# A change to a kernel

A Trainium2 kernel in raw Bass. Each change is traced through the code before it is run; then its result is given, and at the end why.

## The inputs

The reference program's inputs, by name, type and shape:

~~~text
L0_attn_x: float32 [4, 512, 128]
L0_attn_w_qkv: float32 [384, 128]
L0_attn_w_o: float32 [128, 128]
L0_ffn_Wqkv: float32 [6, 128, 3072]
L0_ffn_q_scale: float32 [6, 64]
L0_ffn_k_scale: float32 [6, 64]
L0_ffn_Wo: float32 [6, 1024, 128]
L0_ffn_ln_g: float32 [6, 128]
L0_ffn_ln_b: float32 [6, 128]
L0_ffn_W1: float32 [6, 128, 682]
L0_ffn_b1: float32 [6, 682]
L0_ffn_W2: float32 [6, 341, 128]
L0_ffn_b2: float32 [6, 128]
~~~

## The kernel

This version passes the check below. Parts that the changes do not touch are left out, as marked.

~~~python
from contextlib import ExitStack
import concourse.bass as bass
import numpy as np
from concourse import mybir
F32 = mybir.dt.float32
BF16 = mybir.dt.bfloat16
F32R = mybir.dt.float32r
ALU = mybir.AluOpType
ACT = mybir.ActivationFunctionType
AX_X = mybir.AxisListType.X
P = 128
SEQS, SEQ = 4, 512
TPS = SEQ // P
DEPTH = 6
PASSES = 2
HEADS, DH = 16, 64
INNER = HEADS * DH
HALF = INNER // 2
UH = HEADS // 2
PAIRS = UH // 2
WIN = 32
WPT = P // WIN
KEYS = 2 * WIN
HID = int(P * 4 * 2 / 3)
CHUNKS = [(c, min(P, HID - c)) for c in range(0, HID, P)]
NCH = len(CHUNKS)
UPS = 2 * TPS
# ... lines 28 to 34 stand in the diff
ONE, DMA_ONE = 1, 16
BLOCKS = 6
HS = SEQ // 2
MEAN_AT, VAR_AT, SPREAD_AT, NORM_AT, GATED_AT, DOWN_AT, ADD_AT = 3, 4, 5, 6, 7, 8, 9
TAIL = UPS + 2
def rotary_base():
    half = np.arange(0, DH, 2, dtype=np.float32)
    inv_freq = (1.0 / np.float32(10000.0) ** (half / np.float32(DH))).astype(np.float32)
# ... lines 43 to 45 left out
    base = (half + 0.4 * DH) / (1.4 * DH)
    power = (t - SEQ // 2) / (WIN // 2)
# ... lines 48 to 57 left out
def score_mask():
    ws, hp, q, first, g, key = np.meshgrid(
        np.arange(2), np.arange(2), np.arange(WIN), np.arange(2), np.arange(2), np.arange(KEYS), indexing="ij")
# ... lines 61 to 64 left out
def build(nc, x, w_qkv, w_o, Wqkv, Wo, W1, W2, scales_dram, vecs_dram, rot_dram, mask_dram, ident_dram, out):
    ctx = ExitStack()
    with ctx:
        def sb(name, shape, dt=F32):
            return ctx.enter_context(nc.sbuf_tensor(name, shape, dt))
        def sem(name):
            return ctx.enter_context(nc.semaphore(name))
        ident = sb("ident", [P, P])
# ... lines 73 to 75 left out
        minus_half = sb("minus_half", [P, UH * 2])
        mask = sb("mask", [P, 2, 2 * KEYS], BF16)
        rot_base = sb("rot_base", [P, TPS, 2, 2, DH])
        rot = [sb(f"rot{i}", [P, TPS, 2, 2, DH]) for i in range(2)]
        scales = sb("scales", [P, DEPTH, 2, DH])
        vecs = sb("vecs", [P, DEPTH, 3 + 2 * NCH])
# ... lines 82 to 88 stand in the diff
        w2 = sb("w2", [P, NCH, P])
        x0 = sb("x0", [P, SEQS, SEQ])
        xa = sb("xa", [P, SEQS, SEQ])
# ... lines 92 to 94 left out
        sq = sb("sq", [P, 2 * UH, DH])
        rotated = sb("rotated", [P, 4, 2, UH, DH])
# ... lines 97 to 101 left out
        ss = [sb(f"ss{h}", [P, 2 * UH]) for h in range(2)]
        ss_raw = sb("ss_raw", [P, 2 * UH])
        ss_log = sb("ss_log", [P, 2 * UH])
        guess = [sb(f"guess{h}", [P, 2 * UH]) for h in range(2)]
        three = sb("three", [P, 2 * UH])
        residue = sb("residue", [P, 2 * UH])
# ... lines 108 to 122 stand in the diff
        fn_hi = sb("fn_hi", [P, SEQ], F32R)
        fn_lo = sb("fn_lo", [P, SEQ], F32R)
        var = sb("var", [P, TPS])
# ... lines 126 to 136 left out
        tr0, tr1, s_ps, f_ps = (ctx.enter_context(nc.psum_tensor(n, [P, 512], F32)) for n in ("tr0", "tr1", "s_ps", "f_ps"))
        o_ps = ctx.enter_context(nc.psum_tensor("o_ps", [P, 2, 512], F32))
# ... lines 139 to 143 left out
        zeros_ready = sem("zeros_ready")
# ... lines 145 to 148 left out
        wo_in = sem("wo_in")
# ... lines 150 to 156 left out
        w1_split = sem("w1_split")
        xs_in = sem("xs_in")
        xs_hi_ready = sem("xs_hi_ready")
        xs_split = sem("xs_split")
        qk_ready = sem("qk_ready")
        v_ready = sem("v_ready")
        sq_ready = sem("sq_ready")
        summed = sem("summed")
# ... lines 165 to 167 left out
        ss_ready = sem("ss_ready")
        rot_parts = sem("rot_parts")
        rot_added = sem("rot_added")
        rn_ready = sem("rn_ready")
        qkn_ready = sem("qkn_ready")
        qtp_ready = sem("qtp_ready")
        ktp_ready = sem("ktp_ready")
        qt_ready = sem("qt_ready")
        kt_ready = sem("kt_ready")
        s_ready = sem("s_ready")
        mask_ready = sem("mask_ready")
        max_ready = sem("max_ready")
        dif_ready = sem("dif_ready")
        prob_ready = sem("prob_ready")
        ptp_ready = sem("ptp_ready")
        pt_ready = sem("pt_ready")
        vn_ready = sem("vn_ready")
        vhead_in = [sem(f"vhead_in{h}") for h in range(2)]
        vs_in = [sem(f"vs_in{h}") for h in range(2)]
# ... lines 187 to 194 stand in the diff
        fs_in = sem("fs_in")
        fcen_ready = sem("fcen_ready")
        fsq_ready = sem("fsq_ready")
# ... lines 198 to 200 left out
        frstd_ready = sem("frstd_ready")
# ... lines 202 to 229 left out
        def live(p, u):
            return p * UPP <= u < (p + 1) * UPP
# ... lines 232 to 237 left out
        def layer_slot(p, n):
            return (n // UPL, n % UPL) if live(p, n) else (0, -1)
        def layers_done(p, it):
            return max(0, it - SEQS * (p * DEPTH) - SEQS + 1) + p * SEQS * DEPTH
        block = ctx.enter_context(nc.Block())
        @block.sync
        def _(sp):
            for released in (*vs_in, *vtail_in):
                sp.sem_inc(released, DMA_ONE)
            sp.dma_start(xtok[:, :, :], x.rearrange("(n p) d -> p n d", p=P)).then_inc(x_in, 16)
            sp.dma_start(ident[:, :], ident_dram).then_inc(consts_in, 16)
            def load_block(g, b):
                k = g * BLOCKS + b
                if k >= 2:
                    sp.wait_ge(wqkv_split, k - 1)
# ... lines 253 to 259 stand in the diff
            def load_w2(g):
                sp.wait_ge(fy_ready, ONE + SEQS * g)
                for j, (c, n) in enumerate(CHUNKS):
                    sp.dma_start(w2[0:n, j, :], W2[g % DEPTH, c:c + n, :]).then_inc(w2_in, 16)
            def stage_tokens(p, it):
                if it % (SEQS * DEPTH) < SEQS:
                    sp.wait_ge(mac_ready, SEQS * 2 * p + it % SEQS + 1)
                else:
                    sp.wait_ge(xa_ready, ONE + it - SEQS + 1)
                sp.wait_ge(xs_split, ONE + it)
                s = it % SEQS
                sp.dma_start(xs[0:DH, :], xa[0:DH, s, :]).then_inc(xs_in, 16)
                sp.dma_start(xs[DH:P, 1:SEQ], xa[DH:P, s, 0:SEQ - 1]).then_inc(xs_in, 16)
            def shift_ffn(it):
                sp.wait_ge(y_added, ONE + UPS * (it + 1))
                sp.wait_ge(fcen_ready, ONE + it)
                s = it % SEQS
                sp.dma_start(fs[0:DH, :], xa[0:DH, s, :]).then_inc(fs_in, 16)
                sp.dma_start(fs[DH:P, 1:SEQ], xa[DH:P, s, 0:SEQ - 1]).then_inc(fs_in, 16)
            def shift_values(U):
                TG, h = U // 2, U % 2
                sp.wait_ge(o_ready, ONE + max(0, U - 1))
                sp.wait_ge(vtail_in[h], TG * 16 + DMA_ONE)
                sp.dma_start(vs[h][0:WIN, :, :], vtail[h][0:WIN, :, :]).then_inc(vhead_in[h], 16)
                sp.wait_ge(vn_ready, ONE + U + 1)
                sp.dma_start(vs[h][WIN:P, :, :], vn[h][0:P - WIN, :, :]).then_inc(vs_in[h], 16)
                sp.wait_ge(vhead_in[h], TG * 16 + 16)
                sp.dma_start(vtail[h][0:WIN, :, :], vn[h][P - WIN:P, :, :]).then_inc(vtail_in[h], 16)
            load_block(0, 0)
            load_block(0, 1)
            sp.dma_start(rot_base[:, :, :, :, :].rearrange("p t c a d -> p (t c a d)"), rot_dram).then_inc(consts_in, 16)
            sp.dma_start(mask[:, :, :], mask_dram).then_inc(consts_in, 16)
            sp.dma_start(scales[:, :, :, :], scales_dram.unsqueeze(0).to_broadcast([P, DEPTH, 2, DH])).then_inc(vecs_in, 16)
            sp.dma_start(vecs[:, :, :], vecs_dram).then_inc(vecs_in, 16)
            sp.dma_start(wqkv_rows[:, :], w_qkv[2 * P:3 * P, :]).then_inc(mid_w_in, 16)
            sp.dma_start(wo_rows[:, :], w_o).then_inc(mid_w_in, 16)
# ... lines 296 to 300 left out
            for p in range(PASSES):
                stage_tokens(p, p * SEQS * DEPTH)
                for n in slots(p):
# ... lines 304 to 310 left out
                    if g + 1 < PASSES * DEPTH:
# ... lines 312 to 318 left out
                        load_w2(g)
            sp.wait_ge(tokens_ready, SEQS)
            sp.dma_start(out.rearrange("(n p) d -> p n d", p=P), xtok[:, :, :]).then_inc(out_done, 16)
# ... lines 322 to 339 stand in the diff
                cols = slice(b * HALF, (b + 1) * HALF)
                nc.gpsimd.tensor_tensor(wqkv_lo[g % 2][:, cols], staging[k % 2][:, :], wqkv_hi[g % 2][:, cols], ALU.subtract
                                        ).then_inc(wqkv_split, 1)
            def split_w1(g):
                pool.wait_ge(w1_hi_ready, g + 1)
                nc.gpsimd.tensor_tensor(w1_lo[:, :], w1[:, :], w1_hi[:, :], ALU.subtract).then_inc(w1_split, 1)
            def rotary_tables(g, t):
                pool.wait_ge(rot_parts, ONE + UPL * max(0, g - 1))
                pool.wait_ge(vecs_in, 32)
                pool.wait_ge(consts_in, 48)
                nc.gpsimd.tensor_tensor(rot[g % 2][:, t, :, :, :].rearrange("p c a d -> p c (a d)"),
                                        rot_base[:, t, :, :, :].rearrange("p c a d -> p c (a d)"),
                                        scales[:, g % DEPTH, :, :].rearrange("p a d -> p (a d)").unsqueeze(1).to_broadcast([P, 2, 2 * DH]),
                                        ALU.mult).then_inc(rot_ready, 1)
            def add_rotated(U):
# ... lines 355 to 360 stand in the diff
                nc.gpsimd.tensor_tensor(residue[:, :], guess[h][:, :], guess[h][:, :], ALU.mult).then_inc(newton_step, 1)
                pool.wait_ge(newton_step, 3 * U + 1)
                nc.gpsimd.tensor_tensor(residue[:, :], residue[:, :], ss[h][:, :], ALU.mult).then_inc(newton_step, 1)
# ... lines 364 to 366 left out
                pool.wait_ge(qkn_ready, ONE + U)
                nc.gpsimd.tensor_tensor(rn[:, :], guess[h][:, :], residue[:, :], ALU.mult).then_inc(rn_ready, 1)
            def normalise(U):
                h = U % 2
                pool.wait_ge(rn_ready, ONE + U + 1)
                pool.wait_ge(rot_added, ONE + U + 1)
                folded = rot_c[h].rearrange("p a h d -> p (a h) d")
                nc.gpsimd.tensor_tensor(folded, folded, rn[:, :].unsqueeze(2).to_broadcast([P, 2 * UH, DH]), ALU.mult
                                        ).then_inc(qkn_ready, 1)
# ... lines 376 to 381 left out
            for b in range(BLOCKS):
                split_low(0, b)
            for p in range(PASSES):
# ... lines 385 to 390 stand in the diff
                    if (it := ffn_of(p, n, VAR_AT + 1)) is not None:
                        pool.wait_ge(fvar_ready, ONE + it + 1)
                        nc.gpsimd.tensor_tensor(rstd[:, :], var[:, :], minus_half[:, 0:TPS], ALU.pow).then_inc(frstd_ready, 1)
# ... lines 394 to 396 left out
                    if g + 1 < PASSES * DEPTH:
# ... lines 398 to 401 left out
                    if live(p, n + 2):
# ... lines 403 to 407 left out
        def _(act):
            for released in (sq_ready, qt_ready, kt_ready, prob_ready, pt_ready, vn_ready, ot_ready, fd_ready, fsq_ready,
                             fn_hi_ready, gate_ready, guess_ready, mask_ready):
                act.sem_inc(released, ONE)
            act.wait_ge(consts_in, 48)
            nc.scalar.activation(ident16[:, :], ident[:, :], ACT.Copy).then_inc(consts_ready, 1)
            for s in range(SEQS):
                act.wait_ge(tx_ready, s + 1)
                nc.scalar.activation(x0[:, s, :], wide[s][:, :], ACT.Copy).then_inc(x0_ready, 1)
            def macaron_squares(n):
# ... lines 418 to 420 left out
                nc.scalar.activation(mac_fd[s], wide[s][:, :], ACT.Copy).then_inc(mfd_ready, 1)
            def split_high(g, b):
                k = g * BLOCKS + b
                act.wait_ge(block_in[k % 2], 16 * (k // 2 + 1))
                act.wait_ge(v_ready, ONE + UPL * max(0, g - 1))
                nc.scalar.activation(wqkv_hi[g % 2][:, b * HALF:(b + 1) * HALF], staging[k % 2][:, :], ACT.Copy
                                     ).then_inc(wqkv_hi_ready, 1)
            def split_w1_high(g):
                act.wait_ge(w1_in, 16 * g + 16)
                act.wait_ge(gated_ps, ONE + 2 * NCH * SEQS * g)
                nc.scalar.activation(w1_hi[:, :], w1[:, :], ACT.Copy).then_inc(w1_hi_ready, 1)
            def tokens_high(it):
                act.wait_ge(xs_in, 32 * it + 32)
                act.wait_ge(v_ready, ONE + UPS * max(0, it - 1))
                nc.scalar.activation(xs_hi[it % 2][:, :], xs[:, :], ACT.Copy).then_inc(xs_hi_ready, 1)
            def squares(U):
                act.wait_ge(qk_ready, ONE + U + 1)
                act.wait_ge(summed, ONE + U)
                nc.scalar.activation(sq[:, :, :].rearrange("p a d -> p (a d)"), qk_ps[:, :, :].rearrange("p a n -> p (a n)"),
                                     ACT.Square).then_inc(sq_ready, 1)
            def first_guess(U):
                h = U % 2
                act.wait_ge(ss_ready, ONE + U + 1)
                nc.scalar.activation(ss_log[:, :], ss[h][:, :], ACT.Ln).then_inc(logs_ready, 1)
                act.wait_ge(logs_ready, U + 1)
                act.wait_ge(rn_ready, ONE + max(0, U - 1))
                nc.scalar.activation(guess[h][:, :], ss_log[:, :], ACT.Exp, scale=-0.5).then_inc(guess_ready, 1)
            def queries(U):
                act.wait_ge(qtp_ready, ONE + U + 1)
                act.wait_ge(s_ready, ONE + max(0, U - 1))
                nc.scalar.activation(qt[U % 2][:, :, :].rearrange("p a n -> p (a n)"), tr0[:, :], ACT.Copy).then_inc(qt_ready, 1)
            def keys(U):
                act.wait_ge(ktp_ready, ONE + U + 1)
                at = WIN + U // 2 % TPS * P
                nc.scalar.activation(kt[U % 2][:, :, at:at + P], tr1[:, :].rearrange("p (a n) -> p a n", a=PAIRS),
                                     ACT.Copy).then_inc(kt_ready, 1)
            def place_mask(U):
                act.wait_ge(dif_ready, ONE + U)
                nc.scalar.activation(s_ps[:, :].rearrange("p (a k) -> p a k", a=PAIRS),
                                     mask[:, min(U // 2 % TPS, 1), :].unsqueeze(1).to_broadcast([P, PAIRS, 2 * KEYS]), ACT.Copy
                                     ).then_inc(mask_ready, 1)
            def exps(U):
                act.wait_ge(dif_ready, ONE + U + 1)
                nc.scalar.activation(prob[U % 2][:, :, :], prob[U % 2][:, :, :], ACT.Exp, scale=QK_SCALE).then_inc(prob_ready, 1)
            def values(U):
                TG, h = U // 2, U % 2
                act.wait_ge(v_ready, ONE + U + 1)
# ... lines 468 to 482 stand in the diff
                nc.scalar.activation(fsq[:, :], f_ps[:, :], ACT.Square).then_inc(fsq_ready, 1)
                nc.scalar.activation(fd[:, :], f_ps[:, :], ACT.Copy).then_inc(fd_ready, 1)
            def normed_high(it):
                l = it // SEQS % DEPTH
# ... lines 487 to 489 left out
            def gates(it):
                l = it // SEQS % DEPTH
# ... lines 492 to 499 left out
                split_high(0, b)
            act.wait_ge(vecs_in, 32)
            nc.scalar.preload_act_table_set("natural_log_exp_and_others")
# ... lines 503 to 529 stand in the diff
                    if m == 8:
                        split_w1_high(g)
                    if (it := staged_for(p, n, 1)) is not None:
# ... lines 533 to 541 left out
                if p == 0:
# ... lines 543 to 545 left out
                    nc.scalar.activation(wvT[:, :], tr0[:, 0:P], ACT.Copy)
                    nc.scalar.activation(woT[:, :], tr0[:, P:2 * P], ACT.Copy).then_inc(tw_out, 1)
                    act.wait_ge(vsum_ps, 1)
                    nc.scalar.activation(vsum[:, :], tr1[:, 0:SEQS], ACT.Copy).then_inc(vsum_ready, 1)
            for s in range(SEQS):
                act.wait_ge(tx_ready, SEQS + s + 1)
                nc.scalar.activation(xtok[:, s * TPS:(s + 1) * TPS, :].rearrange("p n d -> p (n d)"), wide[s][:, :],
# ... lines 553 to 563 stand in the diff
                s = n % SEQS
                dve.wait_ge(mvarp_ready, n + 1)
                nc.vector.tensor_scalar(mac_var[:, s, :], wide[s][:, 0:TPS], EPS, None, ALU.add).then_inc(mvar_ready, 1)
            def macaron_out(n):
                s = n % SEQS
                dve.wait_ge(mrb_ready, n + 1)
                nc.vector.tensor_tensor(xa[:, s, :], mac_fd[s], wide[s][:, :], ALU.mult).then_inc(mac_ready, 1)
# ... lines 571 to 575 left out
            def tokens_low(it):
                dve.wait_ge(xs_hi_ready, it + 1)
                nc.vector.tensor_tensor(xs_lo[it % 2][:, :], xs[:, :], xs_hi[it % 2][:, :].bitcast(F32), ALU.subtract
                                        ).then_inc(xs_split, 1)
            def rotate(U):
                h, t, g = U % 2, U // 2 % TPS, U // UPL
                dve.wait_ge(sq_ready, ONE + U + 1)
                dve.wait_ge(ktp_ready, ONE + max(0, U - 1))
# ... lines 584 to 590 left out
                dve.wait_ge(rot_added, ONE + max(0, U - 1))
                for lo in (0, H2):
                    to = H2 - lo
                    last = nc.vector.tensor_tensor(rot_s[h][:, :, :, to:to + H2], src[:, :, :, lo:lo + H2], part(1, lo, H2), ALU.mult)
                last.then_inc(rot_parts, 1)
            def square_sums(U):
                h = U % 2
                dve.wait_ge(sq_ready, ONE + U + 1)
                dve.wait_ge(ss_ready, ONE + U)
                nc.vector.tensor_reduce(ss_raw[:, :], sq[:, :, :], AX_X, ALU.add).then_inc(summed, 1)
                dve.wait_ge(summed, ONE + U + 1)
                dve.wait_ge(rn_ready, ONE + max(0, U - 1))
                nc.vector.tensor_scalar(ss[h][:, :], ss_raw[:, :], SQUARE_FLOOR, None, ALU.max).then_inc(ss_ready, 1)
            def row_maxima(U):
                dve.wait_ge(s_ready, ONE + U + 1)
                nc.vector.tensor_reduce(row_max[U % 2][:, :], s_ps[:, :].rearrange("p (a k) -> p a k", k=KEYS), AX_X, ALU.max
                                        ).then_inc(max_ready, 1)
            def differences(U):
                dve.wait_ge(max_ready, ONE + U + 1)
                dve.wait_ge(ptp_ready, ONE + max(0, U - 1))
# ... lines 611 to 631 stand in the diff
            def spread(it):
                l = it // SEQS % DEPTH
                dve.wait_ge(frb_ready, ONE + it + 1)
                nc.vector.scalar_tensor_tensor(fd[:, :], fd[:, :], vecs[:, l, 0:1], f_ps[:, :], ALU.mult, ALU.mult).then_inc(fn_ready, 1)
            def normed_low(it):
                l = it // SEQS % DEPTH
                dve.wait_ge(fn_hi_ready, ONE + it + 1)
                nc.vector.scalar_tensor_tensor(fn_lo[:, :], fd[:, :], vecs[:, l, 1:2], fn_hi[:, :].bitcast(F32), ALU.add, ALU.subtract
                                               ).then_inc(fn_split, 1)
            def hidden(it):
                l = it // SEQS % DEPTH
                for i in range(2 * NCH):
                    j, (_, m) = i // 2, CHUNKS[i // 2]
                    half = slice((i % 2) * HS, (i % 2 + 1) * HS)
                    dve.wait_ge(gate_ready, ONE + 2 * NCH * it + i + 1)
                    nc.vector.scalar_tensor_tensor(hid[j][0:m, half], gated_banks[i % 3][0:m, 0:HS], vecs[0:m, l, 3 + j:4 + j],
                                                   gate[i % 3][0:m, :], ALU.add, ALU.mult).then_inc(hid_ready, 1)
            def add_ffn(it):
                l, s = it // SEQS % DEPTH, it % SEQS
                dve.wait_ge(fy_ready, ONE + it + 1)
                nc.vector.scalar_tensor_tensor(xa[:, s, :], f_ps[:, :], vecs[:, l, 2:3], xa[:, s, :], ALU.add, ALU.add).then_inc(xa_ready, 1)
            for p in range(PASSES):
                if p == 0:
                    dve.wait_ge(x0_ready, SEQS)
# ... lines 656 to 667 stand in the diff
                        variance(it)
                    if (it := ffn_of(p, n, SPREAD_AT + 1)) is not None:
                        spread(it)
                    if (it := ffn_of(p, n, NORM_AT + 1)) is not None:
                        normed_low(it)
                    if (it := ffn_of(p, n, ADD_AT)) is not None:
# ... lines 674 to 679 stand in the diff
                    if live(p, n + 2):
                        square_sums(n + 2)
                dve.wait_ge(xa_ready, ONE + SEQS * DEPTH * (p + 1))
                for s in range(SEQS):
                    nc.vector.scalar_tensor_tensor(x0[:, s, :], xa[:, s, :], 0.5, x0[:, s, :], ALU.mult, ALU.add
                                                   ).then_inc(x0_ready, 1)
                if p == 0:
                    macaron_ln(SEQS)
                    dve.wait_ge(mac_ready, 2 * SEQS)
                    nc.vector.tensor_reduce(hsum[:, :], xa[:, :, :], AX_X, ALU.add).then_inc(hsum_ready, 1)
                    dve.wait_ge(ymid_ps, 1)
                    dve.wait_ge(x0_ready, 2 * SEQS)
                    nc.vector.tensor_tensor(x0[:, :, :], x0[:, :, :], f_ps[:, 0:SEQS].unsqueeze(2).to_broadcast([P, SEQS, SEQ]), ALU.add
                                            ).then_inc(x0_ready, SEQS)
# ... lines 694 to 700 stand in the diff
            pe.wait_ge(consts_ready, 2)
            pe.wait_ge(x_in, 16)
            for s in range(SEQS):
                for j in range(TPS):
                    last = nc.tensor.transpose(wide[s][:, j * P:(j + 1) * P], xtok[:, s * TPS + j, :], ident[:, :])
                last.then_inc(tx_ready, 1)
            def macaron_ln(n0):
# ... lines 708 to 710 left out
                for s in range(SEQS):
                    pe.wait_ge(mfd_ready, n0 + s + 1)
                    for c in range(TPS):
                        last = nc.tensor.matmul(wide[s][:, c:c + 1], mac_sq[s][:, c * P:(c + 1) * P], mean_mat[:, 0:1],
                                                start=True, stop=True)
                    last.then_inc(mvarp_ready, 1)
                for s in range(SEQS):
                    pe.wait_ge(mrstd_ready, n0 + s + 1)
                    for c in range(TPS):
                        last = nc.tensor.matmul(wide[s][:, c * P:(c + 1) * P], mac_rstd[:, s, c:c + 1].to_broadcast([P, P]),
                                                ident[:, :], start=True, stop=True)
                    last.then_inc(mrb_ready, 1)
            def project(dst, U, part):
# ... lines 724 to 726 left out
                cols = slice(part * INNER + h * HALF, part * INNER + (h + 1) * HALF)
                nc.tensor.matmul(dst, hi, wqkv_hi[g % 2][:, cols], start=True, stop=False)
                nc.tensor.matmul(dst, hi, wqkv_lo[g % 2][:, cols], start=False, stop=False)
                return nc.tensor.matmul(dst, lo, wqkv_hi[g % 2][:, cols], start=False, stop=True)
            def project_qk(U):
                pe.wait_ge(rot_parts, ONE + U)
                if U % UPS == 0:
                    pe.wait_ge(xs_split, ONE + U // UPS + 1)
# ... lines 735 to 737 left out
                project(qk_ps[:, 1, :], U, 1).then_inc(qk_ready, 1)
            def project_v(U):
                pe.wait_ge(qt_ready, ONE + U + 1)
                project(tr0[:, :], U, 2).then_inc(v_ready, 1)
            def query_heads(p, U):
# ... lines 743 to 749 stand in the diff
                    pe.wait_ge(hid_ready, ONE + 2 * NCH * it + 5)
                for a in range(PAIRS):
                    last = nc.tensor.transpose(tr0[:, a * P:(a + 1) * P],
                                               rot_c[h][:, 0, 2 * a:2 * a + 2, :].rearrange("p h d -> p (h d)"), ident[:, :])
# ... lines 754 to 764 stand in the diff
                    last = nc.tensor.transpose(tr1[:, a * P:(a + 1) * P],
                                               rot_c[h][:, 1, 2 * a:2 * a + 2, :].rearrange("p h d -> p (h d)"), ident[:, :])
                last.then_inc(ktp_ready, 1)
            def scores(U):
                h, t = U % 2, U // 2 % TPS
                if U % UPP == 0:
                    nc.tensor.matmul(s_ps[:, :], ident16[:, :], mask[:, 0, :].unsqueeze(1).to_broadcast([P, PAIRS, 2 * KEYS]),
                                     start=True, stop=False, skip_group_check=True)
                else:
                    pe.wait_ge(mask_ready, ONE + U - U // UPP)
                pe.wait_ge(kt_ready, ONE + U + 1)
                for a in range(PAIRS):
                    for gg in range(2):
                        for ws in range(2):
                            for hp in range(2):
                                w, c = 2 * gg + ws, 2 * ws + hp
                                rows = slice(hp * DH, (hp + 1) * DH)
                                at = t * P + w * WIN
                                last = nc.tensor.matmul(
                                    s_ps[c * WIN:(c + 1) * WIN, (2 * a + gg) * KEYS:(2 * a + gg + 1) * KEYS],
                                    qt[h][rows, a, w * WIN:(w + 1) * WIN], kt[h][rows, a, at:at + KEYS],
# ... lines 786 to 843 stand in the diff
                pe.wait_ge(xa_ready, ONE + it)
                nc.tensor.matmul(f_ps[:, :], centre_mat[:, :], fs[:, :], start=True, stop=True).then_inc(fcen_ready, 1)
            def variances(it):
                pe.wait_ge(fd_ready, ONE + it + 1)
                for c in range(TPS):
                    last = nc.tensor.matmul(f_ps[:, c:c + 1], fsq[:, c * P:(c + 1) * P], mean_mat[:, 0:1], start=True, stop=True)
                last.then_inc(fvarp_ready, 1)
            def spread(it):
                pe.wait_ge(frstd_ready, ONE + it + 1)
                for c in range(TPS):
                    last = nc.tensor.matmul(f_ps[:, c * P:(c + 1) * P], rstd[:, c:c + 1].to_broadcast([P, P]), ident[:, :],
                                            start=True, stop=True)
                last.then_inc(frb_ready, 1)
            def gated(p, n, it):
                pe.wait_ge(fn_split, ONE + it + 1)
                pe.wait_ge(w1_split, ONE + it // SEQS + 1)
                for i in range(2 * NCH):
# ... lines 861 to 869 stand in the diff
                        dst = gated_banks[i % 3][0:m, part * HS:(part + 1) * HS]
                        cols = slice(part * HID + c, part * HID + c + m)
                        nc.tensor.matmul(dst, w1_hi[:, cols], fn_hi[:, half], start=True, stop=False)
                        nc.tensor.matmul(dst, w1_hi[:, cols], fn_lo[:, half], start=False, stop=False)
                        last = nc.tensor.matmul(dst, w1_lo[:, cols], fn_hi[:, half], start=False, stop=True)
                    last.then_inc(gated_ps, 1)
            def down(it):
                pe.wait_ge(w2_in, 16 * NCH * (it // SEQS + 1))
                pe.wait_ge(hid_ready, ONE + 2 * NCH * (it + 1))
                for j, (c, m) in enumerate(CHUNKS):
                    last = nc.tensor.matmul(f_ps[:, :], w2[0:m, j, :], hid[j][0:m, :], start=j == 0, stop=j == NCH - 1)
                last.then_inc(fy_ready, 1)
            for p in range(PASSES):
                macaron_ln(2 * p * SEQS)
                pe.wait_ge(mac_ready, 2 * p * SEQS + SEQS)
                for n in slots(p):
                    after_gated = (it := ffn_of(p, n - 1, GATED_AT)) is not None
                    if after_gated and not live(p, n):
                        pe.wait_ge(hid_ready, ONE + 2 * NCH * (it + 1))
                    if live(p, n + 2) and after_gated:
# ... lines 890 to 906 stand in the diff
                        centre(it)
                    if (it := ffn_of(p, n, VAR_AT)) is not None:
                        variances(it)
                    if (it := ffn_of(p, n, SPREAD_AT)) is not None:
# ... lines 911 to 918 stand in the diff
                    macaron_ln(SEQS)
                    pe.wait_ge(mid_w_in, 32)
                    pe.wait_ge(mac_ready, 2 * SEQS)
                    nc.tensor.transpose(tr0[:, 0:P], wqkv_rows[:, :], ident[:, :])
                    nc.tensor.transpose(tr0[:, P:2 * P], wo_rows[:, :], ident[:, :]).then_inc(tw_ready, 1)
                    pe.wait_ge(tw_out, 1)
                    pe.wait_ge(hsum_ready, 1)
                    nc.tensor.matmul(tr1[:, 0:SEQS], wvT[:, :], hsum[:, :], start=True, stop=True).then_inc(vsum_ps, 1)
                    pe.wait_ge(vsum_ready, 1)
                    nc.tensor.matmul(f_ps[:, 0:SEQS], woT[:, :], vsum[:, :], start=True, stop=True).then_inc(ymid_ps, 1)
            for s in range(SEQS):
                pe.wait_ge(x0_ready, 3 * SEQS + s + 1)
                for j in range(TPS):
                    last = nc.tensor.transpose(wide[s][:, j * P:(j + 1) * P], x0[:, s, j * P:(j + 1) * P], ident[:, :])
                last.then_inc(tx_ready, 1)
def layer_vectors(ln_g, ln_b, b1, b2):
    out = np.zeros((P, DEPTH, 3 + 2 * NCH), np.float32)
    for i, v in enumerate((ln_g, ln_b, b2)):
        out[:, :, i] = v.T
    for part in range(2):
        for j, (c, n) in enumerate(CHUNKS):
# ... lines 940 to 946 stand in the diff
    from concourse.bass_utils import run_bass_kernel_spmd
    given = {name.removeprefix("L0_"): np.asarray(a) for name, a in inputs.items()}
    x = given["attn_x"]
    nc = bacc.Bacc("TRN2", target_bir_lowering=False, num_devices=1)
    arrays = {
        "x_dram": x.reshape(-1, P),
# ... lines 953 to 971 left out
~~~

## The check

Each version is built for the chip and then run in the instruction-level simulator with its race detector on. The run must end, and the outputs must be finite and agree with the reference within bounds. A version can fail by a data race, a semaphore race, a deadlock, NaN or inf, wrong values, a read of memory that it has not written, or a refusal by the build. The simulator fills memory that was never written with NaN and refuses most reads of bytes that still belong to an earlier tile. The race detector takes semaphore waits and drains, with what follows from them, as order. Queue order serves between TensorE's matmuls and transposes, except in the row-tile case below; on another engine it does not order a compute instruction's write after an earlier compute instruction's read, whatever the distance. It also counts as data races, when nothing orders them, two engines on one PSUM bank and 32-partition quadrant, reads included; two matmuls from different row tiles of one tiling mode into one bank and quadrant; and two Pool instructions in which different Q7 cores both read or both write the same 16 partitions, the cores being counted from each operand's start partition. A wait on an engine's compute instruction covers its earlier compute instructions. Most reads of SBUF or PSUM bytes last written under another tensor's name are refused, padding included.

## Change 1, to the kernel above

~~~diff
--- before.py
+++ after.py
@@ -28,7 +28,6 @@
 UPL = UPS * SEQS
 UPP = UPL * DEPTH
 QK_SCALE = 8.0
-DV = DH + 1
 SQUARE_FLOOR = 1e-24
 EPS = 1e-5
 MASKED = -1e30
@@ -82,7 +81,7 @@
         staging = [sb(f"staging{i}", [P, HALF]) for i in range(2)]
         wqkv_hi = [sb(f"wqkv_hi{i}", [P, 3 * INNER], F32R) for i in range(2)]
         wqkv_lo = [sb(f"wqkv_lo{i}", [P, 3 * INNER], F32R) for i in range(2)]
-        wo = [sb(f"wo{i}", [P, 2, PAIRS // 2, 2, P]) for i in range(2)]
+        wo = [sb(f"wo{i}", [P, 2, PAIRS, P]) for i in range(2)]
         w1 = sb("w1", [P, 2 * HID])
         w1_hi = sb("w1_hi", [P, 2 * HID], F32R)
         w1_lo = sb("w1_lo", [P, 2 * HID], F32R)
@@ -108,15 +107,15 @@
         rn = sb("rn", [P, 2 * UH])
         qt = [sb(f"qt{h}", [P, PAIRS, P]) for h in range(2)]
         kt = [sb(f"kt{h}", [P, PAIRS, WIN + SEQ]) for h in range(2)]
-        vn = [sb(f"vn{h}", [P, UH, DV]) for h in range(2)]
-        vs = [sb(f"vs{h}", [P, UH, DV]) for h in range(2)]
-        vtail = [sb(f"vtail{h}", [P, UH, DV]) for h in range(2)]
+        vn = [sb(f"vn{h}", [P, UH, DH]) for h in range(2)]
+        vs = [sb(f"vs{h}", [P, UH, DH]) for h in range(2)]
+        vtail = [sb(f"vtail{h}", [P, UH, DH]) for h in range(2)]
         prob = [sb(f"prob{h}", [P, PAIRS * 2, KEYS]) for h in range(2)]
         row_max = [sb(f"row_max{h}", [P, PAIRS * 2]) for h in range(2)]
-        rden = sb("rden", [P, 2, PAIRS])
+        den = sb("den", [P, PAIRS * 2])
+        rden = [sb(f"rden{h}", [P, PAIRS * 2]) for h in range(2)]
         pt = [sb(f"pt{h}", [P, PAIRS, P]) for h in range(2)]
-        on = [sb(f"on{h}", [P, 2, PAIRS, DH]) for h in range(2)]
-        ot = [sb(f"ot{h}", [P, 2, PAIRS // 2, 2, 2, WIN]) for h in range(2)]
+        ot = [sb(f"ot{h}", [P, 2, PAIRS, KEYS]) for h in range(2)]
         fs = sb("fs", [P, SEQ])
         fd = sb("fd", [P, SEQ])
         fsq = sb("fsq", [P, SEQ])
@@ -187,8 +186,8 @@
         vtail_in = [sem(f"vtail_in{h}") for h in range(2)]
         o_ready = sem("o_ready")
         rden_ready = sem("rden_ready")
-        on_ready = sem("on_ready")
-        otp_ready = sem("otp_ready")
+        den_ready = sem("den_ready")
+        probn_ready = sem("probn_ready")
         ot_ready = sem("ot_ready")
         y_ready = sem("y_ready")
         y_added = sem("y_added")
@@ -253,7 +252,7 @@
                 sp.dma_start(staging[k % 2][:, :], Wqkv[g % DEPTH, :, b * HALF:(b + 1) * HALF]).then_inc(block_in[k % 2], 16)
             def load_wo(g):
                 sp.wait_ge(y_ready, ONE + UPL * max(0, g - 1))
-                sp.dma_start(wo[g % 2][:, :, :, :, :].rearrange("p c g b n -> p (c g b n)"), Wo[g % DEPTH, :, :]).then_inc(wo_in, 16)
+                sp.dma_start(wo[g % 2][:, :, :, :].rearrange("p h a n -> p (h a n)"), Wo[g % DEPTH, :, :]).then_inc(wo_in, 16)
             def load_w1(g):
                 sp.wait_ge(w1_split, ONE + g)
                 sp.dma_start(w1[:, :], W1[g % DEPTH, :, :]).then_inc(w1_in, 16)
@@ -322,18 +321,17 @@
             sp.wait_ge(out_done, 16)
         @block.gpsimd
         def _(pool):
-            for released in (rn_ready, rot_added, qkn_ready, w1_split, frstd_ready):
+            for released in (rn_ready, rot_added, qkn_ready, probn_ready, w1_split, frstd_ready):
                 pool.sem_inc(released, ONE)
             for h in range(2):
                 nc.gpsimd.memset(vtail[h][:, :, :], 0.0).then_inc(zeros_ready, 1)
                 nc.gpsimd.memset(kt[h][:, :, :], 0.0).then_inc(zeros_ready, 1)
-                nc.gpsimd.memset(vn[h][:, :, DH:DV], 1.0).then_inc(zeros_ready, 1)
             nc.gpsimd.memset(three[:, :], 3.0)
             nc.gpsimd.memset(mean_mat[:, :], 1.0 / P).then_inc(zeros_ready, 1)
             nc.gpsimd.memset(minus_half[:, :], -0.5).then_inc(zeros_ready, 1)
             nc.gpsimd.memset(xs[:, 0:1], 0.0).then_inc(zeros_ready, 1)
             nc.gpsimd.memset(fs[:, 0:1], 0.0).then_inc(zeros_ready, 1)
-            pool.wait_ge(zeros_ready, 10)
+            pool.wait_ge(zeros_ready, 8)
             def split_low(g, b):
                 k = g * BLOCKS + b
                 pool.wait_ge(wqkv_hi_ready, k + 1)
@@ -355,6 +353,12 @@
                 pool.wait_ge(rot_parts, ONE + U + 1)
                 h = U % 2
                 nc.gpsimd.tensor_tensor(rot_c[h], rot_c[h], rot_s[h], ALU.add).then_inc(rot_added, 1)
+            def scale_probs(U):
+                h = U % 2
+                pool.wait_ge(rden_ready, ONE + U + 1)
+                nc.gpsimd.tensor_tensor(prob[h][:, :, :], prob[h][:, :, :],
+                                        rden[h][:, :].unsqueeze(2).to_broadcast([P, 2 * PAIRS, KEYS]), ALU.mult
+                                        ).then_inc(probn_ready, 1)
             def inverse_norms(U):
                 h = U % 2
                 pool.wait_ge(guess_ready, ONE + U + 1)
@@ -385,6 +389,8 @@
                 for s in range(SEQS):
                     macaron_std(2 * p * SEQS + s)
                 for n in slots(p):
+                    if live(p, n - 1):
+                        scale_probs(n - 1)
                     if live(p, n + 1):
                         inverse_norms(n + 1)
                         normalise(n + 1)
@@ -468,15 +474,15 @@
                 act.wait_ge(vs_in[h], TG * 16 + DMA_ONE)
                 act.wait_ge(vtail_in[h], TG * 16 + DMA_ONE)
                 act.wait_ge(o_ready, ONE + max(0, U - 1))
-                nc.scalar.activation(vn[h][:, :, 0:DH], tr0[:, :].rearrange("p (h d) -> p h d", d=DH), ACT.Copy).then_inc(vn_ready, 1)
+                nc.scalar.activation(vn[h][:, :, :], tr0[:, :].rearrange("p (h d) -> p h d", d=DH), ACT.Copy).then_inc(vn_ready, 1)
             def weights_out(U):
                 act.wait_ge(ptp_ready, ONE + U + 1)
                 act.wait_ge(o_ready, ONE + max(0, U - 1))
                 nc.scalar.activation(pt[U % 2][:, :, :].rearrange("p a n -> p (a n)"), tr1[:, :], ACT.Copy).then_inc(pt_ready, 1)
             def outputs(U):
-                act.wait_ge(otp_ready, ONE + U + 1)
+                act.wait_ge(o_ready, ONE + U + 1)
                 act.wait_ge(y_ready, ONE + max(0, U - 1))
-                nc.scalar.activation(ot[U % 2][:, :, :, :, :, :].rearrange("p a b c d q -> p (a b c d q)"), tr0[:, :],
+                nc.scalar.activation(ot[U % 2][:, :, :, :].rearrange("p g a q -> p g (a q)"), o_ps[:, :, 0:PAIRS * KEYS],
                                      ACT.Copy).then_inc(ot_ready, 1)
             def centred(it):
                 act.wait_ge(fcen_ready, ONE + it + 1)
@@ -503,27 +509,26 @@
             for p in range(PASSES):
                 for s in range(SEQS):
                     macaron_squares(2 * p * SEQS + s)
-                act.wait_ge(zeros_ready, 10)
+                act.wait_ge(zeros_ready, 8)
                 tokens_high(p * SEQS * DEPTH)
                 for n in slots(p):
+                    if live(p, n - 2):
+                        outputs(n - 2)
+                    if live(p, n - 1):
+                        exps(n - 1)
                     if live(p, n):
                         queries(n)
-                    if live(p, n - 1):
-                        exps(n - 1)
+                        keys(n)
+                    if live(p, n + 1):
+                        first_guess(n + 1)
                     if live(p, n) and n % UPP:
                         place_mask(n)
-                    if live(p, n + 1):
-                        first_guess(n + 1)
-                    if live(p, n):
-                        keys(n)
                     if live(p, n + 2):
                         squares(n + 2)
                     if live(p, n):
                         values(n)
                     if live(p, n - 1):
                         weights_out(n - 1)
-                    if live(p, n - 2):
-                        outputs(n - 2)
                     g, m = layer_slot(p, n)
                     if g + 1 < PASSES * DEPTH and m >= 0 and m % 4 == 2 and m // 4 < BLOCKS:
                         split_high(g + 1, m // 4)
@@ -553,11 +558,11 @@
                                      ACT.Copy).then_inc(tokens_ready, 1)
         @block.vector
         def _(dve):
-            for released in (summed, ss_ready, rot_parts, max_ready, dif_ready, rden_ready, on_ready, y_added, xs_split,
+            for released in (summed, ss_ready, rot_parts, max_ready, dif_ready, rden_ready, y_added, xs_split,
                              fvar_ready, fn_ready, fn_split, hid_ready, xa_ready):
                 dve.sem_inc(released, ONE)
             dve.wait_ge(consts_in, 48)
-            dve.wait_ge(zeros_ready, 10)
+            dve.wait_ge(zeros_ready, 8)
             nc.vector.tensor_tensor(centre_mat[:, :], ident[:, :], mean_mat[:, :], ALU.subtract).then_inc(consts_ready, 1)
             dve.wait_ge(vecs_in, 32)
             def macaron_variance(n):
@@ -611,21 +616,20 @@
                 nc.vector.tensor_tensor(prob[U % 2][:, :, :], s_ps[:, :].rearrange("p (a k) -> p a k", k=KEYS),
                                         row_max[U % 2][:, :].unsqueeze(2).to_broadcast([P, 2 * PAIRS, KEYS]), ALU.subtract
                                         ).then_inc(dif_ready, 1)
-            def weighed():
-                return o_ps[:, :, 0:PAIRS * DV].rearrange("p g (a d) -> p g a d", d=DV)
-            def output_norm(U):
-                dve.wait_ge(o_ready, ONE + U + 1)
-                nc.vector.reciprocal(rden[:, :, :].unsqueeze(3), weighed()[:, :, :, DH:DV]).then_inc(rden_ready, 1)
-                dve.wait_ge(rden_ready, ONE + U + 1)
-                dve.wait_ge(otp_ready, ONE + max(0, U - 1))
-                nc.vector.tensor_tensor(on[U % 2][:, :, :, :], weighed()[:, :, :, 0:DH],
-                                        rden[:, :, :].unsqueeze(3).to_broadcast([P, 2, PAIRS, DH]), ALU.mult).then_inc(on_ready, 1)
+            def prob_sums(U):
+                h = U % 2
+                dve.wait_ge(prob_ready, ONE + U + 1)
+                dve.wait_ge(rden_ready, ONE + U)
+                nc.vector.tensor_reduce(den[:, :], prob[h][:, :, :], AX_X, ALU.add).then_inc(den_ready, 1)
+                dve.wait_ge(den_ready, U + 1)
+                dve.wait_ge(probn_ready, ONE + max(0, U - 1))
+                nc.vector.reciprocal(rden[h][:, :], den[:, :]).then_inc(rden_ready, 1)
             def add_output(U):
                 dve.wait_ge(y_ready, ONE + U + 1)
                 dve.wait_ge(y_added, ONE + U)
                 s, t = U // UPS % SEQS, U // 2 % TPS
                 cols = xa[:, s, t * P:(t + 1) * P]
-                nc.vector.tensor_tensor(cols, tr1[:, 0:P], cols, ALU.add).then_inc(y_added, 1)
+                nc.vector.tensor_tensor(cols, tr0[:, 0:P], cols, ALU.add).then_inc(y_added, 1)
             def variance(it):
                 dve.wait_ge(fvarp_ready, ONE + it + 1)
                 nc.vector.tensor_scalar(var[:, :], f_ps[:, 0:TPS], EPS, None, ALU.add).then_inc(fvar_ready, 1)
@@ -656,12 +660,10 @@
                 macaron_ln(2 * p * SEQS)
                 tokens_low(p * SEQS * DEPTH)
                 for n in slots(p):
-                    if live(p, n - 3):
-                        add_output(n - 3)
+                    if live(p, n - 1):
+                        prob_sums(n - 1)
                     if (it := ffn_of(p, n, GATED_AT + 1)) is not None:
                         hidden(it)
-                    if live(p, n - 2):
-                        output_norm(n - 2)
                     if (it := staged_for(p, n, 2)) is not None:
                         tokens_low(it)
                     if (it := ffn_of(p, n, VAR_AT + 1)) is not None:
@@ -674,6 +676,8 @@
                         add_ffn(it)
                     if live(p, n + 2):
                         rotate(n + 2)
+                    if live(p, n - 2):
+                        add_output(n - 2)
                     if live(p, n):
                         row_maxima(n)
                         differences(n)
@@ -694,7 +698,7 @@
                     dve.wait_ge(x0_ready, 3 * SEQS)
         @block.tensor
         def _(pe):
-            for released in (qk_ready, v_ready, qtp_ready, ktp_ready, s_ready, ptp_ready, o_ready, otp_ready, y_ready, fcen_ready,
+            for released in (qk_ready, v_ready, qtp_ready, ktp_ready, s_ready, ptp_ready, o_ready, y_ready, fcen_ready,
                              fvarp_ready, frb_ready, gated_ps, fy_ready):
                 pe.sem_inc(released, ONE)
             pe.wait_ge(consts_in, 48)
@@ -743,7 +747,7 @@
                 h = U % 2
                 pe.wait_ge(qkn_ready, ONE + U + 1)
                 if live(p, U - 3):
-                    pe.wait_ge(ot_ready, ONE + U - 2)
+                    pe.wait_ge(y_added, ONE + U - 2)
                 else:
                     pe.wait_ge(vn_ready, ONE + U)
                 if (it := ffn_of(p, U - 1, GATED_AT)) is not None:
@@ -754,11 +758,10 @@
                 last.then_inc(qtp_ready, 1)
             def key_heads(p, U):
                 h = U % 2
-                if live(p, U - 3):
-                    pe.wait_ge(y_added, ONE + U - 2)
+                if live(p, U - 2):
+                    pe.wait_ge(pt_ready, ONE + U - 1)
                 else:
                     pe.wait_ge(kt_ready, ONE + U)
-                    pe.wait_ge(pt_ready, ONE + max(p * UPP, U - 1))
                 if (it := ffn_of(p, U - 1, GATED_AT)) is not None:
                     pe.wait_ge(hid_ready, ONE + 2 * NCH * (it + 1))
                 for a in range(PAIRS):
@@ -786,58 +789,43 @@
                                     start=False, stop=True, skip_group_check=True)
                 last.then_inc(s_ready, 1)
             def prob_major(p, U):
-                pe.wait_ge(prob_ready, ONE + U + 1)
+                pe.wait_ge(probn_ready, ONE + U + 1)
                 if live(p, U + 1):
                     pe.wait_ge(kt_ready, ONE + U + 2)
                 else:
-                    pe.wait_ge(y_added, ONE + U - 1)
+                    pe.wait_ge(pt_ready, ONE + U)
                 for a in range(PAIRS):
                     last = nc.tensor.transpose(tr1[:, a * P:(a + 1) * P],
                                                prob[U % 2][:, 2 * a:2 * a + 2, :].rearrange("p g k -> p (g k)"), ident[:, :])
                 last.then_inc(ptp_ready, 1)
-            def out_major(p, U):
-                pe.wait_ge(on_ready, ONE + U + 1)
-                if live(p, U + 2):
-                    pe.wait_ge(vn_ready, ONE + U + 3)
-                else:
-                    pe.wait_ge(ot_ready, ONE + U)
-                for gg in range(2):
-                    for pg in range(PAIRS // 2):
-                        c = gg * (PAIRS // 2) + pg
-                        last = nc.tensor.transpose(tr0[:, c * P:(c + 1) * P],
-                                                   on[U % 2][:, gg, 2 * pg:2 * pg + 2, :].rearrange("p a d -> p (a d)"), ident[:, :])
-                last.then_inc(otp_ready, 1)
             def weigh_values(U):
                 TG, h = U // 2, U % 2
                 pe.wait_ge(pt_ready, ONE + U + 1)
                 pe.wait_ge(vs_in[h], TG * 16 + 16 + DMA_ONE)
                 pe.wait_ge(vhead_in[h], TG * 16 + 16)
-                pe.wait_ge(on_ready, ONE + U)
-                for gg in range(2):
-                    rows = slice(gg * KEYS, (gg + 1) * KEYS)
-                    for a in range(PAIRS):
-                        for ws in range(2):
-                            for hp in range(2):
-                                c = 2 * ws + hp
+                pe.wait_ge(ot_ready, ONE + U)
+                for a in range(PAIRS):
+                    for ws in range(2):
+                        for hp in range(2):
+                            for gg in range(2):
+                                c, rows = 2 * ws + hp, slice(gg * KEYS, (gg + 1) * KEYS)
+                                at = a * KEYS + ws * WIN
                                 last = nc.tensor.matmul(
-                                    o_ps[c * WIN:(c + 1) * WIN, gg, a * DV:(a + 1) * DV], pt[h][rows, a, c * WIN:(c + 1) * WIN],
-                                    (vn if ws else vs)[h][rows, 2 * a + hp, :], start=True, stop=True, skip_group_check=True)
+                                    o_ps[hp * DH:(hp + 1) * DH, gg, at:at + WIN], (vn if ws else vs)[h][rows, 2 * a + hp, :],
+                                    pt[h][rows, a, c * WIN:(c + 1) * WIN], start=True, stop=True, skip_group_check=True)
                 last.then_inc(o_ready, 1)
             def project_out(p, U):
                 h, g = U % 2, U // UPL
                 pe.wait_ge(ot_ready, ONE + U + 1)
-                if live(p, U + 1):
-                    pe.wait_ge(pt_ready, ONE + U + 2)
+                if live(p, U + 2):
+                    pe.wait_ge(vn_ready, ONE + U + 3)
                 else:
                     pe.wait_ge(y_added, ONE + U)
                 if U % UPL == 0:
                     pe.wait_ge(wo_in, 16 * (g + 1))
-                n = 0
-                for pg in range(PAIRS // 2):
-                    for hp in range(2):
-                        last = nc.tensor.matmul(tr1[:, 0:P], wo[g % 2][:, h, pg, hp, :], ot[h][:, :, pg, :, hp, :],
-                                                start=n == 0, stop=n == PAIRS - 1)
-                        n += 1
+                for a in range(PAIRS):
+                    last = nc.tensor.matmul(tr0[:, 0:P], wo[g % 2][:, h, a, :], ot[h][:, :, a, :],
+                                            start=a == 0, stop=a == PAIRS - 1)
                 last.then_inc(y_ready, 1)
             def centre(it):
                 pe.wait_ge(fs_in, 32 * it + 32)
@@ -861,9 +849,9 @@
                     c, m = CHUNKS[i // 2]
                     half = slice((i % 2) * HS, (i % 2 + 1) * HS)
                     if i == 1:
-                        pe.wait_ge(ot_ready, ONE + min(n - 1, (p + 1) * UPP))
+                        pe.wait_ge(y_added, ONE + min(n - 1, (p + 1) * UPP))
                     if i == 2:
-                        pe.wait_ge(y_added, ONE + min(n - 1, (p + 1) * UPP))
+                        pe.wait_ge(pt_ready, ONE + min(n, (p + 1) * UPP))
                     if i >= 3:
                         pe.wait_ge(hid_ready, ONE + 2 * NCH * it + i - 2)
                     for part in range(2):
@@ -890,17 +878,16 @@
                         project_qk(n + 2)
                     if live(p, n):
                         query_heads(p, n)
+                        key_heads(p, n)
                     if live(p, n + 2) and not after_gated:
                         project_qk(n + 2)
                     if live(p, n):
-                        key_heads(p, n)
                         project_v(n)
+                        scores(n)
                     if live(p, n - 1):
                         prob_major(p, n - 1)
-                    if live(p, n):
-                        scores(n)
                     if live(p, n - 2):
-                        out_major(p, n - 2)
+                        project_out(p, n - 2)
                     if live(p, n - 1):
                         weigh_values(n - 1)
                     if (it := ffn_of(p, n, MEAN_AT)) is not None:
@@ -911,8 +898,6 @@
                         spread(it)
                     if (it := ffn_of(p, n, DOWN_AT)) is not None:
                         down(it)
-                    if live(p, n - 2):
-                        project_out(p, n - 2)
                     if (it := ffn_of(p, n, GATED_AT)) is not None:
                         gated(p, n, it)
                 if p == 0:
@@ -940,7 +925,7 @@
             out[0:n, :, 3 + part * NCH + j] = b1[:, part * HID + c:part * HID + c + n].T
     return out
 def wo_rows_by_pair(w):
-    return w.reshape(DEPTH, HEADS // 4, 2, 2, DH, P).transpose(0, 2, 4, 1, 3, 5).reshape(DEPTH, P, -1)
+    return w.reshape(DEPTH, HEADS // 2, P, P).transpose(0, 2, 1, 3).reshape(DEPTH, P, -1)
 def kernel(**inputs):
     import ml_dtypes
     from concourse import bacc
~~~

### Trace

1. The diff, hunk by hunk.
   - `DV` is removed. `wo` becomes [P,2,4,128]; `vn`/`vs`/`vtail` become [P,8,64].
   - `rden` becomes two [P,8] buffers and `den` is new. `on` is removed; `ot` becomes [P,2,4,64].
   - `on_ready`/`otp_ready` are replaced by `den_ready`/`probn_ready`. The `load_wo` view changes.
   - Pool: a release of `probn_ready`, two memsets fewer, `zeros_ready` 10 to 8, and new `scale_probs` at the slot start.
   - ACT: `values` writes all of `vn`; `outputs` reads both `o_ps` banks; the slot order changes.
   - DVE: `prob_sums` replaces `output_norm` and stands before `hidden`; `add_output` reads `tr0` and runs at n-2 instead of n-3.
   - PE: `out_major` is removed; waits change in `query_heads`, `key_heads`, `prob_major`, `weigh_values`, `project_out` and `gated`; the slot order changes; the host layout of Wo changes.

2. Does the new algebra address the right data?
   - `weigh_values` writes `o_ps[hp*64:(hp+1)*64, gg, at:at+32]` with at = a*64+ws*32. For a=3, ws=1 this is columns 224..255, inside `0:PAIRS*KEYS` = 256.
   - The token is gg*64+ws*32+q, which matches `ot[h][:, :, a, :]` as 2x64 = 128 columns.
   - The host reshape to (8 pairs, 128, 128) puts pair h*4+a on partitions (hp d), matching `wo[g % 2][:, h, a, :]`. The layout is consistent.

3. Do row tiles collide in PSUM? gg=0 uses rows 0-63 and bank 0 of `o_ps`; gg=1 uses rows 64-127 and bank 1. Each bank sees one row tile only. Each product has `start=True` and nothing accumulates over it, so cleared bits do no harm.

4. `zeros_ready` count: two memsets for each h make 4, and `mean_mat`, `minus_half`, `xs`, `fs` make 8. The printed waits ask for 8. `vn` has no ones column left to initialise, and `values` writes all of it.

5. Buffers of the new softmax path.
   - `den` is rewritten after `rden_ready` ONE+U, which is the reciprocal of U-1. `den_ready` has no release and is awaited at U+1, which matches.
   - `rden[h]` is rewritten after `probn_ready` ONE+U-1, which is `scale_probs(U-2)`.
   - `scale_probs` writes `prob[h]` after `rden_ready`, and that reciprocal waited on the reduce which read `prob`.
   - `differences(U)` waits on `ptp_ready` ONE+U-1, which comes after `scale_probs(U-2)` and `prob_major(U-2)`. No race appears here. Both Pool operands start at partition 0.

6. `tr0` and `tr1` reuse.
   - In a middle slot n, `tr0` goes to `query_heads(n)`, then `project_v(n)` after `qt_ready`, then `project_out(n-2)` after `vn_ready` ONE+n+1, which is `values(n)`. The next slot's `query_heads(n+1)` waits on `y_added` ONE+n-1, which is `add_output(n-2)`.
   - `tr1` goes to `key_heads(n)` after `pt_ready` of n-2, then `prob_major(n-1)` after `kt_ready` of n.
   - At the tail, with L the last unit, `project_out(L-1)` waits for `add_output(L-2)` and `prob_major(L)` for `weights_out(L-1)`. These close.
   - `o_ps` is rewritten after `ot_ready` ONE+U; `ot` is rewritten after `y_ready` ONE+U-1. Both are the needed previous readers.

7. Can an ordinary slot without gating block?
   - DVE `prob_sums(n-1)` needs `prob_ready` from ACT `exps(n-1)` in slot n. That follows `outputs(n-2)`, which needs `weigh_values(n-2)` of PE slot n-1. `exps(n-1)` itself needs `differences(n-1)` of DVE slot n-1.
   - Pool then scales, and PE `prob_major(n-1)` proceeds. An ordinary slot runs through.

8. What happens when PE runs `gated` in slot n-1? `hidden(it)` runs on DVE in slot n, under `ffn_of(p, n, GATED_AT + 1)`. PE, for i >= 3, waits `pe.wait_ge(hid_ready, ONE + 2 * NCH * it + i - 2)`. HID = 341 gives NCH = 3, so i runs 0..5. For it=0, i=3, PE needs `hid_ready` = ONE+1, the first multiply of `hidden(0)`.

9. What stands before that multiply on DVE? The new slot begins `if live(p, n - 1): prob_sums(n - 1)`, then `hidden(it)`. `prob_sums(n-1)` executes `dve.wait_ge(prob_ready, ONE + U + 1)` with U=n-1. Only `exps(n-1)` makes that increment, and ACT reaches it in its slot n.

10. Where does ACT run `gates(it)`? The call itself is left out.
   - The printed ACT slot from `for n in slots(p):` down to `weights_out(n - 1)` has no gates call, so it stands later in a slot.
   - If it belonged to ACT slot n, it would follow `queries(n)`. That waits on `qtp_ready` from `query_heads(n)`, which waits on `hid_ready` ONE+6*it+5, so on five gates. The passing order would have hung as well.
   - Hence the gates are issued in ACT slot n-1, before `exps(n-1)` of slot n. The function takes `it` alone and `hidden` expects six `gate_ready` increments per `it`. Its body is left out, but a gate i reads the result of gated product i and so cannot precede it.

11. Run it=0 by hand.
   - PE slot n-1 issues products 0, 1, 2, then stops at i=3 for `hidden` i=0.
   - ACT finishes gates 0..2 and stops at gate 3 for product 3.
   - DVE finishes slot n-1 and enters `prob_sums(n-1)`, stopped for `exps(n-1)`.
   - `exps(n-1)` is behind gate 3 in ACT's queue.
   - The cycle is PE i=3, DVE `hidden` i=0, DVE `prob_sums(n-1)`, ACT `exps(n-1)`, ACT gate 3, PE i=3.

12. Could something open this cycle?
   - The old DVE slot had `add_output(n-3)` before `hidden`. Its `y_ready` came from PE `project_out(n-3)` in slot n-1, before `gated`, so it did not depend on ACT slot n. `output_norm` stood after `hidden`.
   - Each queue issues in order; the Trainium skill's PSUM page states strict FIFO for ScalarE and VectorE and program-order matmuls for TensorE. `hidden` cannot pass the blocked wait.
   - `live(p, n-1)` holds at the first gating, since a pass has 192 units and gating of the first sequence comes soon after its 8 units. `prob_ready` has only its initial ONE and one increment per unit, so the target is not met early.

13. Remaining changed waits in `gated`: i=1 waits on `y_added` of n-2 and i=2 on `pt_ready` of n-1. Both are produced in the same slot before ACT's gates and by DVE's own slot, so they close without joining the cycle.

14. Ranking: layouts, space changes and buffer reuse show no earlier fault. The cycle in step 11 is fixed by queue order and holds on every schedule at the first feed-forward gating. The left-out placement of the gates call is pinned by step 10. The forecast is a deadlock.

Verdict before the run: it deadlocks (chance of passing: 5 in 100).

### Result

The version deadlocked.

~~~text
DeadlockException: Deadlock detected!
simulate(): machine quiescent with 44 timeline(s) still parked — deadlock:
  core 0 I-10564: parked on SemWait { wait: SyncWait { sync_type: semaphore, id: 168, ant_name: Some("gated_ps"), wait_mode: sem_ge_imm, wait_value: Some(5), wait_reg: None }, receive_overhead_ns: 4 }
  core 0 I-226: parked on SemWait { wait: SyncWait { sync_type: semaphore, id: 143, ant_name: Some("vn_ready"), wait_mode: sem_ge_imm, wait_value: Some(18), wait_reg: None }, receive_overhead_ns: 0 }
  core 0 I-22967: parked on SemWait { wait: SyncWait { sync_type: semaphore, id: 140, ant_name: Some("prob_ready"), wait_mode: sem_ge_imm, wait_value: Some(17), wait_reg: None }, receive_overhead_ns: 11 }
  core 0 I-35373: parked on SemWait { wait: SyncWait { sync_type: semaphore, id: 170, ant_name: Some("hid_ready"), wait_mode: sem_ge_imm, wait_value: Some(2), wait_reg: None }, receive_overhead_ns: 29 }
  core 0 I-35388: parked on DeviceAcq
~~~

## Trying a fix

Step 11 found this cycle. `gated_ps` 5 is gate 3, `hid_ready` 2 is product 3, and `prob_ready` 17 is `prob_sums(15)` in slot 16; `vn_ready` 18, for `values(16)`, is fallout. Five of 44 parked entries are shown. `hidden(it)` must precede `prob_sums(n - 1)`.

~~~diff
--- before.py
+++ after.py
@@ -661,8 +661,8 @@
                 tokens_low(p * SEQS * DEPTH)
                 for n in slots(p):
+                    if (it := ffn_of(p, n, GATED_AT + 1)) is not None:
+                        hidden(it)
                     if live(p, n - 1):
                         prob_sums(n - 1)
-                    if (it := ffn_of(p, n, GATED_AT + 1)) is not None:
-                        hidden(it)
                     if (it := staged_for(p, n, 2)) is not None:
                         tokens_low(it)
~~~

`hidden` then needs only gates from the preceding ACT slot, so products 3 to 5 finish and ACT reaches `exps(15)`. `prob_sums` follows, feeding Pool and `prob_major`. No count or allocation changes, and each wait of `prob_sums` still stands beside its reads and writes. The remaining risk is a fault hidden after slot 16, at a pass boundary or in the left-out bank aliases; the printed tail waits close. Chance of passing: 88 in 100.

The patched version passed the check.

The run confirms that the deadlock is gone and no later fault stops the check; the patched version was not run on a chip. It cures the fault and keeps the whole change. It gives up only starting `prob_sums(n - 1)` ahead of `hidden(it)` in gating slots. Placing `prob_sums(n - 1)` directly after `tokens_low(it)` would also break the cycle, since it would then follow `hidden(it)` (not run). That the gates run in the preceding ACT slot rests on step 10's inference about left-out lines.

## Why change 1 failed

The deciding rule comes from the code and the Trainium skill's PSUM page: the ScalarE and VectorE queues are strict FIFO and matmuls keep program order, so none of the activations, vector operations and matmuls in this cycle overtakes a blocked wait. In the starting kernel `hidden(it)` followed only `add_output(n - 3)`, whose product preceded `gated` on PE. A chip would hang too (not run).

The trace in hindsight. Steps 8 to 11 decide the case and hold. Step 10 rests on the left-out call and body of `gates`; its inference that ACT issues them in slot n-1 agrees with ACT being parked on `gated_ps` while `prob_ready` lacks unit 15. The pass of the patched version agrees with steps 2 to 7 and 13 on layouts, counts, PSUM reuse and the remaining waits, in the simulator only. No second fault showed.

To carry over. When a change puts a new wait ahead of an existing consumer on one in-order queue, trace whether the awaited instruction sits behind work on another engine that needs that consumer, above all where a ring of buffers (here three gated banks for six products) makes the producer stop part-way.
